# A change to a kernel

A Trainium2 kernel in Tile for eight cores. Each change is traced through the code before it is run; then its result is given, and at the end why.

## The reference

~~~python
import numpy as np
import jax
import jax.numpy as jnp
def _softmax(x, axis=-1):
    return jax.nn.softmax(x, axis=axis)
def _gelu(x):
    return jax.nn.gelu(x, approximate=True)
def _silu(x):
    return jax.nn.silu(x)
def _sigmoid(x):
    return jax.nn.sigmoid(x)
def _layernorm(x, axis=-1, eps=1e-05):
    m = jnp.mean(x, axis=axis, keepdims=True)
    v = jnp.var(x, axis=axis, keepdims=True)
    return (x - m) / jnp.sqrt(v + eps)
def _scatter_add(tgt, idx, src, axis=0):
    return tgt.at[idx].add(src)
def _segment_sum(src, seg, n):
    return jax.ops.segment_sum(src, seg, n)
kernel_name = 'mk_xattn_ffn_d1_seqx_r4_e438a9'
def setup_float32(seed: int=0):
    np.random.seed(seed)
    _w = jnp.asarray
    def _rec_inputs():
        import jax
        import jax.numpy as jnp
        _rk = jax.random.key(0)
        x = -1.394e-06 + 0.9999 * jax.random.normal(jax.random.fold_in(_rk, 1), (8, 512, 256), jnp.float32)
        _lenS = 512 - jax.random.randint(jax.random.fold_in(_rk, 7), (8,), 0, max(1, 512 // 4) + 1, jnp.int32)
        _lenS2 = 512 - jax.random.randint(jax.random.fold_in(_rk, 8), (8,), 0, max(1, 512 // 4) + 1, jnp.int32)
        _ctx_1024P = jax.random.normal(jax.random.fold_in(_rk, 11), (8, 16, 256), jnp.float32)
        _ctx_1024c = jax.random.dirichlet(jax.random.fold_in(_rk, 511), 0.3 * jnp.ones((16,), jnp.float32), (8, 512))
        _ctx_1024t = jnp.einsum('bsk,bkd->bsd', _ctx_1024c, _ctx_1024P)
        _ctx_1024t = _ctx_1024t * jax.lax.rsqrt(jnp.mean(jnp.square(_ctx_1024t)) + 1e-12) * 0.953939
        ctx_1024 = -0.000292821 + 1.00034 * (_ctx_1024t + 0.3 * jax.random.normal(jax.random.fold_in(_rk, 611), (8, 512, 256), jnp.float32))
        return (x, ctx_1024)
    x, ctx_1024 = _rec_inputs()
    def _L0_xattn_setup():
        import jax, jax.numpy as jnp
        import numpy as np
        NUM_HEADS = 16
        D_MODEL = 256
        LN_EPS = 1e-05
        key = jax.random.key(0)
        ks = jax.random.split(key, 10)
        B, S, D = (2, 512, D_MODEL)
        s = 1.0 / np.sqrt(D)
        return {'encoded': jax.random.normal(ks[0], (B, S, D), jnp.float32), 'decoded': jax.random.normal(ks[1], (B, S, D), jnp.float32), 'Wq': jax.random.normal(ks[2], (D, D), jnp.float32) * s, 'bq': jax.random.normal(ks[3], (D,), jnp.float32) * s, 'Wk': jax.random.normal(ks[4], (D, D), jnp.float32) * s, 'bk': jax.random.normal(ks[5], (D,), jnp.float32) * s, 'Wv': jax.random.normal(ks[6], (D, D), jnp.float32) * s, 'bv': jax.random.normal(ks[7], (D,), jnp.float32) * s, 'gamma': jnp.ones((D,), jnp.float32), 'beta': jnp.zeros((D,), jnp.float32)}
    _L0_xattn_all = _L0_xattn_setup()
    _L0_xattn_in = {k: v for k, v in _L0_xattn_all.items() if k in ('Wq', 'bq', 'Wk', 'bk', 'Wv', 'bv', 'gamma', 'beta')}
    del _L0_xattn_all
    def _L0_ffn_setup():
        import jax, jax.numpy as jnp
        import numpy as np
        B, S, H, E = (2, 2048, 256, 8)
        SCALE = 0.5
        key = jax.random.key(0)
        k1, k2 = jax.random.split(key)
        x = jax.random.normal(k1, (B, S, H), dtype=jnp.float32)
        gate_w = jax.random.normal(k2, (E, H), dtype=jnp.float32) * 0.02
        coeff = SCALE * (1.0 + 0.05 * jnp.arange(E, dtype=jnp.float32))
        expert_w = coeff[:, None, None] * jnp.eye(H, dtype=jnp.float32)
        return {'x': x, 'gate_w': gate_w, 'expert_w': expert_w}
    _L0_ffn_all = _L0_ffn_setup()
    _L0_ffn_in = {k: v for k, v in _L0_ffn_all.items() if k in ('gate_w', 'expert_w')}
    del _L0_ffn_all
    return {'x': x, 'ctx_1024': ctx_1024, 'L0_xattn_Wq': _L0_xattn_in['Wq'], 'L0_xattn_bq': _L0_xattn_in['bq'], 'L0_xattn_Wk': _L0_xattn_in['Wk'], 'L0_xattn_bk': _L0_xattn_in['bk'], 'L0_xattn_Wv': _L0_xattn_in['Wv'], 'L0_xattn_bv': _L0_xattn_in['bv'], 'L0_xattn_gamma': _L0_xattn_in['gamma'], 'L0_xattn_beta': _L0_xattn_in['beta'], 'L0_ffn_gate_w': _L0_ffn_in['gate_w'], 'L0_ffn_expert_w': _L0_ffn_in['expert_w']}
def reference_float32(x, ctx_1024, L0_xattn_Wq, L0_xattn_bq, L0_xattn_Wk, L0_xattn_bk, L0_xattn_Wv, L0_xattn_bv, L0_xattn_gamma, L0_xattn_beta, L0_ffn_gate_w, L0_ffn_expert_w):
    import jax
    import jax.numpy as jnp
    def _L0_xattn_ref(encoded, decoded, Wq, bq, Wk, bk, Wv, bv, gamma, beta):
        import jax, jax.numpy as jnp
        import numpy as np
        NUM_HEADS = 16
        D_MODEL = 256
        LN_EPS = 1e-05
        B, Sq, D = decoded.shape
        H = NUM_HEADS
        dh = D // H
        q = decoded @ Wq.T + bq
        k = encoded @ Wk.T + bk
        v = encoded @ Wv.T + bv
        q = q.reshape(B, Sq, H, dh).transpose(0, 2, 1, 3)
        k = k.reshape(B, -1, H, dh).transpose(0, 2, 1, 3)
        v = v.reshape(B, -1, H, dh).transpose(0, 2, 1, 3)
        qk = jnp.einsum('bhqd,bhkd->bhqk', q, k)
        qk = jnp.where(jnp.isnan(qk), -jnp.inf, qk)
        attn = jax.nn.softmax(qk, axis=-1)
        attn = jnp.where(jnp.isnan(attn), 0.0, attn)
        v = jnp.where(jnp.isnan(v), 0.0, v)
        z = jnp.einsum('bhqk,bhkd->bhqd', attn, v)
        z = z.reshape(B, Sq, D)
        x = z + decoded
        mu = jnp.mean(x, axis=-1, keepdims=True)
        var = jnp.var(x, axis=-1, keepdims=True)
        return (x - mu) * jax.lax.rsqrt(var + LN_EPS) * gamma + beta
    def _L0_ffn_ref(x, gate_w, expert_w):
        import jax, jax.numpy as jnp
        import numpy as np
        B, S, H, E = (2, 2048, 256, 8)
        SCALE = 0.5
        scores = jnp.einsum('bsh,eh->bse', x, gate_w)
        chosen = jnp.argmax(scores, axis=-1)
        onehot = jax.nn.one_hot(chosen, gate_w.shape[0], dtype=x.dtype)
        expert_out = jnp.einsum('bsh,efh->bsef', x, expert_w)
        return x + jnp.einsum('bsef,bse->bsf', expert_out, onehot)
    x = x + _L0_xattn_ref(ctx_1024, _layernorm(x, axis=-1), L0_xattn_Wq, L0_xattn_bq, L0_xattn_Wk, L0_xattn_bk, L0_xattn_Wv, L0_xattn_bv, L0_xattn_gamma, L0_xattn_beta)
    x = x + _L0_ffn_ref(_layernorm(x, axis=-1), L0_ffn_gate_w, L0_ffn_expert_w)
    return x
_drawn_inputs = setup_float32
def setup_float32(seed=0):
    import zlib
    import numpy as np
    out = dict(_drawn_inputs(seed))
    spreads = {'L0_xattn_gamma': (1.0, 0.2), 'L0_xattn_beta': (0.0, 0.1)}
    factors = {}
    for name, (base, spread) in spreads.items():
        noise = np.random.default_rng([zlib.crc32(name.encode()), seed]).standard_normal(out[name].shape)
        drawn = base * np.exp(spread * noise) if base else spread * noise
        out[name] = jnp.asarray(drawn.astype(out[name].dtype))
    for name, factor in factors.items():
        out[name] = (out[name] * factor).astype(out[name].dtype)
    return out
def setup_inputs():
    return {k: jnp.asarray(v).astype(jnp.bfloat16) for k, v in setup_float32(0).items()}
def reference(**inputs):
    out = reference_float32(**{k: v.astype(jnp.float32) for k, v in inputs.items()})
    return jax.tree.map(lambda v: v.astype(jnp.bfloat16), out)
~~~

## The kernel

This version passes the check below.

~~~python
from concourse import mybir
BF = mybir.dt.bfloat16
F32 = mybir.dt.float32
I32 = mybir.dt.int32
U32 = mybir.dt.uint32
ALU = mybir.AluOpType
AF = mybir.ActivationFunctionType
def input_shard_spec():
    sp = (("core_a", "core_b", "hbm"), None, None)
    return {"x": sp, "ctx_1024": sp}
def kernel(tc, ins, outs):
    nc = tc.nc
    with (
        tc.sbuf_pool(name="const", bufs=1) as cp,
        tc.sbuf_pool(name="work", bufs=2) as wp,
        tc.sbuf_pool(name="ptile", bufs=8) as pp,
        tc.psum_pool(name="spsum", bufs=2) as sp,
        tc.psum_pool(name="apsum", bufs=1) as ap_,
        tc.psum_pool(name="xpsum", bufs=1) as xp,
        tc.psum_pool(name="mpsum", bufs=2) as mp,
        tc.manual_schedule(),
    ):
        _body(tc, nc, ins, outs[0], cp, wp, pp, sp, ap_, xp, mp)
def _body(tc, nc, ins, out, cp, wp, pp, sp, ap_, xp, mp):
    x, ctx = ins["x"], ins["ctx_1024"]
    x_sb = cp.tile([128, 4, 256], BF, name="x_sb")
    ctxT = cp.tile([128, 2, 512], BF, name="ctxT")
    wkT = cp.tile([128, 2, 256], BF, name="wkT")
    wqT = cp.tile([128, 2, 256], BF, name="wqT")
    wvT = cp.tile([128, 2, 256], BF, name="wvT")
    weT = cp.tile([128, 2, 2048], BF, name="weT")
    rows = cp.tile([1, 3, 256], BF, name="rows")
    gb = cp.tile([128, 2, 256], BF, name="gb")
    gw = cp.tile([8, 256], BF, name="gw")
    xr = x[0].rearrange("(c p) f -> p c f", p=128)
    nc.sync.dma_start(out=x_sb[:, 0, :], in_=xr[:, 0, :])
    nc.scalar.dma_start(out=x_sb[:, 1, :], in_=xr[:, 1, :])
    nc.sync.dma_start_transpose(out=ctxT[:], in_=ctx[0])
    nc.sync.dma_start_transpose(out=wkT[:], in_=ins["L0_xattn_Wk"][:, :])
    nc.sync.dma_start_transpose(out=wqT[:], in_=ins["L0_xattn_Wq"][:, :])
    nc.sync.dma_start_transpose(out=wvT[:], in_=ins["L0_xattn_Wv"][:, :])
    nc.sync.dma_start_transpose(out=weT[:], in_=ins["L0_ffn_expert_w"][:, :, :].rearrange("e f h -> (e f) h"))
    onesm = cp.tile([128, 512], BF, name="onesm")
    ident = cp.tile([128, 128], BF, name="ident")
    negI = cp.tile([128, 128], BF, name="negI")
    iota8 = cp.tile([128, 8], F32, name="iota8")
    iotai = cp.tile([128, 9], I32, name="iotai")
    pbit = cp.tile([128, 1], I32, name="pbit")
    mask = cp.tile([128, 2], F32, name="mask")
    V = cp.tile([128, 4, 16, 32], BF, name="V")
    xb = cp.tile([128, 4, 256], BF, name="xb")
    st1 = cp.tile([128, 4, 6], F32, name="st1")
    mv1 = cp.tile([128, 4, 2], F32, name="mv1")
    rs1 = cp.tile([128, 4], F32, name="rs1")
    xn = cp.tile([128, 4, 256], BF, name="xn")
    KT = cp.tile([128, 2, 512], BF, name="KT")
    QT = cp.tile([128, 2, 2, 512], BF, name="QT")
    xnT = cp.tile([128, 2, 512], BF, name="xnT")
    gT = cp.tile([128, 2, 8], BF, name="gT")
    warm = cp.tile([1, 1], F32, name="warm")
    mhalf = cp.tile([128, 4], F32, name="mhalf")
    nc.vector.memset(onesm[:], 1.0)
    nc.vector.memset(mhalf[:], -0.5)
    nc.scalar.activation(out=warm[:], in_=onesm[0:1, 0:1], func=AF.Exp)
    nc.gpsimd.iota(iotai[:, 8:9], [[0, 1]], base=0, channel_multiplier=1)
    nc.gpsimd.dma_start(out=rows[:, 0, :], in_=ins["L0_xattn_bk"][:].unsqueeze(0))
    nc.gpsimd.affine_select(out=ident[:], in_=onesm[:, 0:128], compare_op=ALU.is_equal, fill=0.0, base=0, pattern=[[-1, 128]], channel_multiplier=1)
    nc.gpsimd.dma_start(out=rows[:, 1, :], in_=ins["L0_xattn_bq"][:].unsqueeze(0))
    nc.gpsimd.dma_start(out=x_sb[:, 2:4, :], in_=xr[:, 2:4, :])
    nc.vector.tensor_scalar(out=pbit[:], in0=iotai[:, 8:9], scalar1=16, scalar2=None, op0=ALU.bitwise_and)
    nc.vector.memset(V[:].rearrange("p a b c -> p (a b c)").bitcast(U32), 0)
    nc.vector.tensor_scalar(out=mask[:, 1:2], in0=pbit[:], scalar1=1.0 / 16.0, scalar2=None, op0=ALU.mult)
    nc.vector.tensor_scalar(out=mask[:, 0:1], in0=pbit[:], scalar1=-1.0 / 16.0, scalar2=1.0, op0=ALU.mult, op1=ALU.add)
    def rstd(dst, var):
        nc.vector.tensor_scalar_add(dst, var, 1e-5)
        nc.gpsimd.tensor_tensor(out=dst, in0=dst, in1=mhalf[:, 0 : dst.shape[1]], op=ALU.pow)
    def ln1a(cs):
        for c in cs:
            nc.vector.bn_stats(st1[:, c, :], x_sb[:, c, :])
        for c in cs:
            nc.vector.bn_aggr(mv1[:, c, :], st1[:, c, :])
        lo, hi = cs[0], cs[-1] + 1
        rstd(rs1[:, lo:hi], mv1[:, lo:hi, 1])
    def ln1b(c):
        nc.vector.tensor_scalar(out=xn[:, c, :], in0=x_sb[:, c, :], scalar1=mv1[:, c, 0:1], scalar2=rs1[:, c : c + 1], op0=ALU.subtract, op1=ALU.mult)
    def dummy(k, n=512):
        ps = sp.tile([128, 1024], F32, name="S")
        for _ in range(k):
            nc.tensor.matmul(ps[:, 0:n], lhsT=onesm[:, 0:128], rhs=onesm[:, 0:n], start=True, stop=True, skip_group_check=True)
    def gates():
        gps = mp.tile([128, 512], F32, name="m")
        for b in range(2):
            nc.tensor.matmul(gps[:, b * 8 : b * 8 + 8], lhsT=gw[:, b * 128 : (b + 1) * 128], rhs=ident[0:8, 0:8], start=True, stop=True, skip_group_check=True)
        nc.vector.tensor_copy(gT[:], gps[:, 0:16].rearrange("p (b e) -> p b e", b=2))
    def proj_bias(ps, i, b, n):
        nc.tensor.matmul(ps[:, 0:n], lhsT=rows[:, i, b * 128 : (b + 1) * 128], rhs=onesm[0:1, 0:n], start=True, stop=False)
    def kproj(ps, b, k0, kn, eng):
        for kb in range(2):
            nc.tensor.matmul(ps[:, 0:kn], lhsT=wkT[:, kb, b * 128 : (b + 1) * 128], rhs=ctxT[:, kb, k0 : k0 + kn], start=False, stop=kb == 1)
        if eng == "act":
            nc.scalar.activation(out=KT[:, b, k0 : k0 + kn], in_=ps[:, 0:kn], func=AF.Copy)
        else:
            nc.vector.tensor_copy(KT[:, b, k0 : k0 + kn], ps[:, 0:kn])
    def xtr(cs):
        n = len(cs) * 128
        ps = xp.tile([128, 2, 256], BF, name="x")
        for i, c in enumerate(cs):
            for kb in range(2):
                nc.tensor.transpose(ps[:, kb, i * 128 : (i + 1) * 128], xn[:, c, kb * 128 : (kb + 1) * 128], ident[:])
        nc.vector.tensor_copy(xnT[:, :, cs[0] * 128 : (cs[-1] + 1) * 128], ps[:, :, 0:n])
    def qproj(ps, b, q0, qn, eng="dve"):
        for kb in range(2):
            nc.tensor.matmul(ps[:, 0:qn], lhsT=wqT[:, kb, b * 128 : (b + 1) * 128], rhs=xnT[:, kb, q0 : q0 + qn], start=False, stop=kb == 1)
        for par in range(2):
            if eng == "both" and par == 0:
                nc.scalar.activation(out=QT[:, b, par, q0 : q0 + qn], in_=ps[:, 0:qn], func=AF.Copy, scale=mask[:, par : par + 1])
            else:
                nc.vector.tensor_scalar(out=QT[:, b, par, q0 : q0 + qn], in0=ps[:, 0:qn], scalar1=mask[:, par : par + 1], scalar2=None, op0=ALU.mult)
    def vproj(kc):
        ps = mp.tile([128, 512], F32, name="m")
        for kb in range(2):
            nc.tensor.matmul(ps[:, 0:256], lhsT=ctxT[:, kb, kc * 128 : (kc + 1) * 128], rhs=wvT[:, kb, :], start=kb == 0, stop=False)
        nc.tensor.matmul(ps[:, 0:256], lhsT=onesm[0:1, 0:128], rhs=rows[:, 2, :], start=False, stop=True)
        nc.vector.tensor_copy(V[:, kc, :, 0:16], ps[:, 0:256].rearrange("p (h d) -> p h d", h=16))
    tiles = [(0, (2 * kp, 2 * kp + 1), qq) for qq in range(4) for kp in range(2)]
    tiles += [(c, (kc,), qh) for c in range(1, 4) for qh in range(2) for kc in range(4)]
    def rhs_cols(t, src):
        c, kcs, qq = t
        if c == 0:
            return src[:, qq * 128 : (qq + 1) * 128]
        return src.rearrange("p (r q) -> p q r", q=16)[:, 8 * qq : 8 * qq + 8, :]
    def qk(t):
        c, kcs, qq = t
        b = c // 2
        S = sp.tile([128, 1024], F32, name="S")
        w = 512 // len(kcs) // 2
        for kk, kc in enumerate(kcs):
            for par in range(2):
                for gi in range(2):
                    g = 2 * (c % 2) + gi
                    o = gi * 512 + (kk * 2 + par) * w
                    dst = S[:, o : o + w]
                    if c:
                        dst = dst.rearrange("p (q r) -> p q r", r=32)
                    nc.tensor.matmul(
                        dst,
                        lhsT=KT[32 * g : 32 * g + 32, b, kc * 128 : (kc + 1) * 128],
                        rhs=rhs_cols(t, QT[32 * g : 32 * g + 32, b, par, :]),
                        start=True, stop=True, skip_group_check=True,
                        tile_position=(32 * g, 0),
                    )
        return S
    def ex(S):
        P = pp.tile([128, 1024], BF, name="P")
        nc.scalar.activation(out=P[:], in_=S[:], func=AF.Exp)
        return P
    def pv(acc, P, t):
        c, kcs, qq = t
        w = 512 // len(kcs) // 2
        for kk, kc in enumerate(kcs):
            for hl in range(4):
                gi, par = hl // 2, hl % 2
                o = gi * 512 + (kk * 2 + par) * w
                nc.tensor.matmul(acc[32 * hl : 32 * hl + 32, qq * w : (qq + 1) * w], lhsT=V[:, kc, 4 * c + hl, :], rhs=P[:, o : o + w], start=kc == 0, stop=kc == 3, tile_position=(0, 32 * hl), skip_group_check=True)
    ctxs = {}
    def zpart(c, acc, h):
        if c not in ctxs:
            ctxs[c] = dict(
                zt=wp.tile([128, 16, 32], F32, name="zt"),
                rec=wp.tile([128, 16], F32, name="rec"),
                y=wp.tile([128, 256], BF, name="y"),
                s1=wp.tile([128, 12], F32, name="s1"),
            )
        d = ctxs[c]
        zt, rec, y, s1 = d["zt"], d["rec"], d["y"], d["s1"]
        q = slice(8 * h, 8 * h + 8)
        f = slice(128 * h, 128 * h + 128)
        if c == 0:
            if h == 0:
                nc.vector.transpose(zt[:], acc[:].rearrange("p (r q) -> p q r", q=16))
        else:
            nc.vector.transpose(zt[:, q, :], acc[:, 256 * h : 256 * h + 256].rearrange("p (q r) -> p q r", r=32))
        nc.vector.reciprocal(rec[:, q], zt[:, q, 16])
        eng = nc.vector if c == 3 else nc.gpsimd
        eng.tensor_tensor(out=zt[:, q, 0:16], in0=zt[:, q, 0:16], in1=rec[:, q].unsqueeze(2).to_broadcast([128, 8, 16]), op=ALU.mult)
        eng.tensor_tensor(out=y[:, f].rearrange("p (q d) -> p q d", d=16), in0=zt[:, q, 0:16], in1=xn[:, c, f].rearrange("p (q d) -> p q d", d=16), op=ALU.add)
    def post(c):
        last = c == 3
        d = ctxs[c]
        y, s1 = d["y"], d["s1"]
        m1 = wp.tile([128, 2], F32, name="m1")
        r1 = wp.tile([128, 1], F32, name="r1")
        for h in range(2):
            nc.vector.bn_stats(s1[:, 6 * h : 6 * h + 6], y[:, 128 * h : 128 * h + 128])
        nc.vector.bn_aggr(m1[:], s1[:])
        rstd(r1[:], m1[:, 1:2])
        t = wp.tile([128, 256], F32, name="t")
        nc.vector.scalar_tensor_tensor(out=t[:], in0=y[:], scalar=m1[:, 0:1], in1=gb[:, 0, :], op0=ALU.subtract, op1=ALU.mult)
        yield
        x2 = wp.tile([128, 256], BF, name="x2")
        sm = wp.tile([128, 1], BF, name="sm")
        with nc.allow_low_precision(reason="row sum feeds a bf16 matmul operand"):
            nc.vector.scalar_tensor_tensor(out=x2[:], in0=t[:], scalar=r1[:], in1=xb[:, c, :], op0=ALU.mult, op1=ALU.add, accum_out=sm[:])
        ps = mp.tile([128, 512], F32, name="m")
        for kb in range(2):
            sl = ps[:, kb * 128 : (kb + 1) * 128]
            nc.tensor.matmul(sl, lhsT=x2[:, kb * 128 : (kb + 1) * 128], rhs=ident[:], start=True, stop=False, skip_group_check=True)
            nc.tensor.matmul(sl, lhsT=sm[:].to_broadcast([128, 128]), rhs=negI[:], start=False, stop=True, skip_group_check=True)
        if not last:
            yield
        x2T = wp.tile([128, 2, 128], BF, name="x2T")
        nc.vector.tensor_copy(x2T[:], ps[:, 0:256].rearrange("p (k q) -> p k q", k=2))
        gps = mp.tile([128, 512], F32, name="m")
        for kb in range(2):
            nc.tensor.matmul(gps[:, 0:8], lhsT=x2T[:, kb, :], rhs=gT[:, kb, :], start=kb == 0, stop=kb == 1)
        s2 = wp.tile([128, 6], F32, name="s2")
        m2 = wp.tile([128, 2], F32, name="m2")
        r2 = wp.tile([128, 1], F32, name="r2")
        nc.vector.bn_stats(s2[:], x2[:])
        nc.vector.bn_aggr(m2[:], s2[:])
        rstd(r2[:], m2[:, 1:2])
        if not last:
            yield
        sc = wp.tile([128, 8], F32, name="sc")
        mx = wp.tile([128, 8], F32, name="mx")
        ix = wp.tile([128, 8], U32, name="ix")
        oh = wp.tile([128, 8], F32, name="oh")
        nc.vector.tensor_copy(sc[:], gps[:, 0:8])
        nc.vector.max(mx[:], sc[:])
        nc.vector.max_index(ix[:], mx[:], sc[:])
        nc.vector.tensor_scalar(out=oh[:], in0=iota8[:], scalar1=ix[:, 0:1], scalar2=None, op0=ALU.is_equal)
        sel = xp.tile([128, 512], F32, name="x")
        nc.tensor.matmul(sel[:, 0:256], lhsT=ident[:], rhs=x2[:], start=True, stop=False)
        accq = []
        def accumulate(stop):
            tmp = accq.pop(0)
            for i in range(2):
                nc.tensor.matmul(sel[:, 0:256], lhsT=ident[:], rhs=tmp[:, i, :], start=False, stop=stop and i == 1)
        for n in range(4):
            if last:
                big = sp.tile([128, 1024], F32, name="S") if n % 2 == 0 else big
                eps_ = big[:, (n % 2) * 512 : (n % 2) * 512 + 512]
            else:
                eps_ = mp.tile([128, 512], F32, name="m")[:]
            for kb in range(2):
                nc.tensor.matmul(eps_, lhsT=x2T[:, kb, :], rhs=weT[:, kb, n * 512 : (n + 1) * 512], start=kb == 0, stop=kb == 1)
            tmp = wp.tile([128, 2, 256], BF, name="tmp%d" % n)
            if last and n % 2 == 1:
                for i in range(2):
                    e = 2 * n + i
                    nc.scalar.activation(out=tmp[:, i, :], in_=eps_[:, i * 256 : (i + 1) * 256], func=AF.Copy, scale=oh[:, e : e + 1])
            else:
                nc.vector.tensor_tensor(out=tmp[:], in0=eps_.rearrange("p (e f) -> p e f", e=2), in1=oh[:, 2 * n : 2 * n + 2].unsqueeze(2).to_broadcast([128, 2, 256]), op=ALU.mult)
            accq.append(tmp)
            if not last:
                if n > 0:
                    accumulate(False)
                yield
        while accq:
            accumulate(len(accq) == 1)
        mr = wp.tile([128, 1], F32, name="mr")
        xq = wp.tile([128, 256], BF, name="xq")
        nc.vector.tensor_tensor(out=mr[:], in0=m2[:, 0:1], in1=r2[:], op=ALU.mult)
        nc.vector.tensor_scalar(out=xq[:], in0=x2[:], scalar1=mr[:], scalar2=None, op0=ALU.subtract)
        if not last:
            yield
        o = wp.tile([128, 256], BF, name="o")
        nc.vector.scalar_tensor_tensor(out=o[:], in0=sel[:, 0:256], scalar=r2[:], in1=xq[:], op0=ALU.mult, op1=ALU.add)
        every = wp.tile([128, 8, 256], BF, name="every")
        with tc.collective(replica_groups=[list(range(8))], shared_outs=[every[:]], sems=1) as cc:
            (recv,) = cc.sems
            cc.remote_dma_broadcast_einops(every[:], o[:], remote_sem=recv, repeat="R p f -> S p R f")
            cc.wait_inc(recv, 16, acquire=[every[:]])
        nc.sync.dma_start(out=out[:, c * 128 : (c + 1) * 128, :].rearrange("r p f -> p r f"), in_=every[:])
    dummy(7)
    ln1a([0])
    kps = mp.tile([128, 512], F32, name="m")
    proj_bias(kps, 0, 0, 256)
    qps = mp.tile([128, 512], F32, name="m")
    proj_bias(qps, 1, 0, 128)
    ln1a([1])
    ln1b(0)
    xtr([0])
    ln1b(1)
    kproj(kps, 0, 0, 256, "act")
    qproj(qps, 0, 0, 128, "both")
    kps = mp.tile([128, 512], F32, name="m")
    proj_bias(kps, 0, 0, 256)
    kproj(kps, 0, 256, 256, "dve")
    S = [qk(tiles[0])]
    nc.gpsimd.dma_start(out=rows[:, 2, :], in_=ins["L0_xattn_bv"][:].unsqueeze(0))
    xtr([1])
    S.append(qk(tiles[1]))
    ln1a([2, 3])
    qps = mp.tile([128, 512], F32, name="m")
    proj_bias(qps, 1, 0, 128)
    qproj(qps, 0, 128, 128)
    nc.gpsimd.dma_start(out=gb[:, 0, :], in_=ins["L0_xattn_gamma"][:].unsqueeze(0).to_broadcast([128, 256]))
    nc.gpsimd.dma_start(out=gb[:, 1, :], in_=ins["L0_xattn_beta"][:].unsqueeze(0).to_broadcast([128, 256]))
    nc.gpsimd.dma_start(out=gw[:], in_=ins["L0_ffn_gate_w"][:, :])
    nc.gpsimd.iota(iotai[:, 0:8], [[1, 8]], base=0, channel_multiplier=0)
    def early():
        ln1b(2)
        ln1b(3)
        vproj(0)
        yield
        xtr([2, 3])
        vproj(1)
        ps = mp.tile([128, 512], F32, name="m")
        proj_bias(ps, 1, 0, 256)
        qproj(ps, 0, 256, 256)
        yield
        nc.vector.memset(V[:, :, :, 16:17], 1.0)
        vproj(2)
        vproj(3)
        yield
        for c in range(4):
            nc.gpsimd.tensor_tensor(out=xb[:, c, :], in0=x_sb[:, c, :], in1=gb[:, 1, :], op=ALU.add)
        nc.vector.tensor_copy(iota8[:], iotai[:, 0:8])
        nc.vector.tensor_scalar(out=negI[:], in0=ident[:], scalar1=-1.0 / 256.0, scalar2=None, op0=ALU.mult)
        yield
        gates()
        yield
        ps = mp.tile([128, 512], F32, name="m")
        proj_bias(ps, 0, 1, 512)
        kproj(ps, 1, 0, 512, "dve")
        yield
        ps = mp.tile([128, 512], F32, name="m")
        proj_bias(ps, 1, 1, 512)
        qproj(ps, 1, 0, 512)
    fillers = [early()]
    def step():
        for g in list(fillers):
            try:
                next(g)
                break
            except StopIteration:
                fillers.remove(g)
    accs = {}
    pend = []
    def drain_pv():
        P, t = pend.pop(0)
        c, kcs, qq = t
        if c not in accs:
            accs[c] = ap_.tile([128, 512], F32, name="acc")
        pv(accs[c], P, t)
        if kcs[-1] == 3:
            if c == 0 and qq == 3:
                zpart(c, accs[c], 0)
                zpart(c, accs[c], 1)
                fillers.append(post(c))
            elif c > 0:
                zpart(c, accs[c], qq)
                if qq == 1:
                    fillers.append(post(c))
    N = len(tiles)
    for n in range(N):
        P = ex(S[n])
        if n == 0:
            step()
        if n + 2 < N:
            S.append(qk(tiles[n + 2]))
        if n >= 4 and n % 2 == 0:
            while pend:
                drain_pv()
        pend.append((P, tiles[n]))
        if n:
            step()
    while pend:
        drain_pv()
    for g in fillers:
        for _ in g:
            pass
~~~

## The check

Each version is built for the chip and then run in the instruction-level simulator with its race detector on. The run must end, and the outputs must be finite and agree with the reference within bounds. A version can fail by a data race, a semaphore race, a deadlock, NaN or inf, wrong values, a read of memory that it has not written, or a refusal by the build. The simulator fills memory that was never written with NaN and refuses most reads of bytes that still belong to an earlier tile. Tile gives a tile its slot at its first write; tiles of one tag take their slots in the order in which the code first writes them, while other ready work may be reordered; a deadlock over slots is found when the kernel is built. The race detector takes semaphore waits and drains, with what follows from them, as order. Queue order serves between TensorE's matmuls and transposes, except in the row-tile case below; on another engine it does not order a compute instruction's write after an earlier compute instruction's read, whatever the distance. It also counts as data races, when nothing orders them, two engines on one PSUM bank and 32-partition quadrant, reads included; two matmuls from different row tiles of one tiling mode into one bank and quadrant; and two Pool instructions in which different Q7 cores both read or both write the same 16 partitions, the cores being counted from each operand's start partition. A wait on an engine's compute instruction covers its earlier compute instructions. Most reads of SBUF or PSUM bytes last written under another tensor's name are refused, padding included.

## Change 1, to the kernel above

~~~diff
--- before.py
+++ after.py
@@ -5,6 +5,7 @@
 U32 = mybir.dt.uint32
 ALU = mybir.AluOpType
 AF = mybir.ActivationFunctionType
+ET = mybir.EngineType
 def input_shard_spec():
     sp = (("core_a", "core_b", "hbm"), None, None)
     return {"x": sp, "ctx_1024": sp}
@@ -14,14 +15,13 @@
         tc.sbuf_pool(name="const", bufs=1) as cp,
         tc.sbuf_pool(name="work", bufs=2) as wp,
         tc.sbuf_pool(name="ptile", bufs=8) as pp,
-        tc.psum_pool(name="spsum", bufs=2) as sp,
+        tc.psum_pool(name="spsum", bufs=3) as sp,
         tc.psum_pool(name="apsum", bufs=1) as ap_,
-        tc.psum_pool(name="xpsum", bufs=1) as xp,
-        tc.psum_pool(name="mpsum", bufs=2) as mp,
-        tc.manual_schedule(),
+        tc.psum_pool(name="mpsum", bufs=1) as mp,
+        tc.manual_schedule(engines={ET.Pool, ET.Activation, ET.SP}),
     ):
-        _body(tc, nc, ins, outs[0], cp, wp, pp, sp, ap_, xp, mp)
-def _body(tc, nc, ins, out, cp, wp, pp, sp, ap_, xp, mp):
+        _body(tc, nc, ins, outs[0], cp, wp, pp, sp, ap_, mp)
+def _body(tc, nc, ins, out, cp, wp, pp, sp, ap_, mp):
     x, ctx = ins["x"], ins["ctx_1024"]
     x_sb = cp.tile([128, 4, 256], BF, name="x_sb")
     ctxT = cp.tile([128, 2, 512], BF, name="ctxT")
@@ -29,7 +29,10 @@
     wqT = cp.tile([128, 2, 256], BF, name="wqT")
     wvT = cp.tile([128, 2, 256], BF, name="wvT")
     weT = cp.tile([128, 2, 2048], BF, name="weT")
-    rows = cp.tile([1, 3, 256], BF, name="rows")
+    rows = cp.tile([1, 2, 16, 2, 16], BF, name="rows")
+    rowv = cp.tile([1, 256], BF, name="rowv")
+    wkD = cp.tile([128, 2, 16, 2, 16], BF, name="wkD")
+    wqD = cp.tile([128, 2, 16, 2, 16], BF, name="wqD")
     gb = cp.tile([128, 2, 256], BF, name="gb")
     gw = cp.tile([8, 256], BF, name="gw")
     xr = x[0].rearrange("(c p) f -> p c f", p=128)
@@ -44,33 +47,28 @@
     ident = cp.tile([128, 128], BF, name="ident")
     negI = cp.tile([128, 128], BF, name="negI")
     iota8 = cp.tile([128, 8], F32, name="iota8")
-    iotai = cp.tile([128, 9], I32, name="iotai")
-    pbit = cp.tile([128, 1], I32, name="pbit")
-    mask = cp.tile([128, 2], F32, name="mask")
+    iotai = cp.tile([128, 8], I32, name="iotai")
     V = cp.tile([128, 4, 16, 32], BF, name="V")
     xb = cp.tile([128, 4, 256], BF, name="xb")
     st1 = cp.tile([128, 4, 6], F32, name="st1")
     mv1 = cp.tile([128, 4, 2], F32, name="mv1")
     rs1 = cp.tile([128, 4], F32, name="rs1")
     xn = cp.tile([128, 4, 256], BF, name="xn")
-    KT = cp.tile([128, 2, 512], BF, name="KT")
-    QT = cp.tile([128, 2, 2, 512], BF, name="QT")
+    KT = cp.tile([128, 4, 512], BF, name="KT")
+    QT = cp.tile([128, 4, 512], BF, name="QT")
     xnT = cp.tile([128, 2, 512], BF, name="xnT")
+    biasc = cp.tile([128, 8], F32, name="biasc")
     gT = cp.tile([128, 2, 8], BF, name="gT")
     warm = cp.tile([1, 1], F32, name="warm")
     mhalf = cp.tile([128, 4], F32, name="mhalf")
     nc.vector.memset(onesm[:], 1.0)
     nc.vector.memset(mhalf[:], -0.5)
     nc.scalar.activation(out=warm[:], in_=onesm[0:1, 0:1], func=AF.Exp)
-    nc.gpsimd.iota(iotai[:, 8:9], [[0, 1]], base=0, channel_multiplier=1)
-    nc.gpsimd.dma_start(out=rows[:, 0, :], in_=ins["L0_xattn_bk"][:].unsqueeze(0))
+    nc.gpsimd.dma_start(out=rows[:, 0], in_=ins["L0_xattn_bk"][:].rearrange("(h d) -> h d", d=16).unsqueeze(1).to_broadcast([16, 2, 16]).unsqueeze(0))
     nc.gpsimd.affine_select(out=ident[:], in_=onesm[:, 0:128], compare_op=ALU.is_equal, fill=0.0, base=0, pattern=[[-1, 128]], channel_multiplier=1)
-    nc.gpsimd.dma_start(out=rows[:, 1, :], in_=ins["L0_xattn_bq"][:].unsqueeze(0))
+    nc.gpsimd.dma_start(out=rows[:, 1], in_=ins["L0_xattn_bq"][:].rearrange("(h d) -> h d", d=16).unsqueeze(1).to_broadcast([16, 2, 16]).unsqueeze(0))
     nc.gpsimd.dma_start(out=x_sb[:, 2:4, :], in_=xr[:, 2:4, :])
-    nc.vector.tensor_scalar(out=pbit[:], in0=iotai[:, 8:9], scalar1=16, scalar2=None, op0=ALU.bitwise_and)
     nc.vector.memset(V[:].rearrange("p a b c -> p (a b c)").bitcast(U32), 0)
-    nc.vector.tensor_scalar(out=mask[:, 1:2], in0=pbit[:], scalar1=1.0 / 16.0, scalar2=None, op0=ALU.mult)
-    nc.vector.tensor_scalar(out=mask[:, 0:1], in0=pbit[:], scalar1=-1.0 / 16.0, scalar2=1.0, op0=ALU.mult, op1=ALU.add)
     def rstd(dst, var):
         nc.vector.tensor_scalar_add(dst, var, 1e-5)
         nc.gpsimd.tensor_tensor(out=dst, in0=dst, in1=mhalf[:, 0 : dst.shape[1]], op=ALU.pow)
@@ -83,85 +81,76 @@
         rstd(rs1[:, lo:hi], mv1[:, lo:hi, 1])
     def ln1b(c):
         nc.vector.tensor_scalar(out=xn[:, c, :], in0=x_sb[:, c, :], scalar1=mv1[:, c, 0:1], scalar2=rs1[:, c : c + 1], op0=ALU.subtract, op1=ALU.mult)
+    def dupw(eng, dst, src, h0, h1):
+        for j in range(2):
+            eng.tensor_copy(dst[:, :, h0:h1, j, :], src[:, :, 16 * h0 : 16 * h1].rearrange("p k (h d) -> p k h d", d=16))
+    def dup(ap, c):
+        return ap[:, 4 * c : 4 * c + 4].rearrange("p h j d -> p (h j d)")
     def dummy(k, n=512):
-        ps = sp.tile([128, 1024], F32, name="S")
+        ps = ap_.tile([128, 512], F32, name="acc")
         for _ in range(k):
             nc.tensor.matmul(ps[:, 0:n], lhsT=onesm[:, 0:128], rhs=onesm[:, 0:n], start=True, stop=True, skip_group_check=True)
+    def biases(bps):
+        for i in range(2):
+            for c in range(4):
+                j = 4 * i + c
+                nc.tensor.matmul(bps[:, j : j + 1], lhsT=dup(rows[:, i], c), rhs=onesm[0:1, 0:1], start=True, stop=True, skip_group_check=True)
+        nc.vector.tensor_copy(biasc[:], bps[:, 0:8])
     def gates():
         gps = mp.tile([128, 512], F32, name="m")
         for b in range(2):
             nc.tensor.matmul(gps[:, b * 8 : b * 8 + 8], lhsT=gw[:, b * 128 : (b + 1) * 128], rhs=ident[0:8, 0:8], start=True, stop=True, skip_group_check=True)
         nc.vector.tensor_copy(gT[:], gps[:, 0:16].rearrange("p (b e) -> p b e", b=2))
-    def proj_bias(ps, i, b, n):
-        nc.tensor.matmul(ps[:, 0:n], lhsT=rows[:, i, b * 128 : (b + 1) * 128], rhs=onesm[0:1, 0:n], start=True, stop=False)
-    def kproj(ps, b, k0, kn, eng):
+    def proj(dst, i, w, src, ps, c, o, n, eng):
         for kb in range(2):
-            nc.tensor.matmul(ps[:, 0:kn], lhsT=wkT[:, kb, b * 128 : (b + 1) * 128], rhs=ctxT[:, kb, k0 : k0 + kn], start=False, stop=kb == 1)
+            nc.tensor.matmul(ps[:, 0:n], lhsT=dup(w[:, kb], c), rhs=src[:, kb, o : o + n], start=kb == 0, stop=kb == 1, skip_group_check=True)
+        bias = biasc[:, 4 * i + c : 4 * i + c + 1]
         if eng == "act":
-            nc.scalar.activation(out=KT[:, b, k0 : k0 + kn], in_=ps[:, 0:kn], func=AF.Copy)
-        else:
-            nc.vector.tensor_copy(KT[:, b, k0 : k0 + kn], ps[:, 0:kn])
-    def xtr(cs):
+            nc.scalar.activation(out=dst[:, c, o : o + n], in_=ps[:, 0:n], func=AF.Identity, bias=bias, scale=1.0)
+        else:
+            nc.vector.tensor_scalar(out=dst[:, c, o : o + n], in0=ps[:, 0:n], scalar1=bias, scalar2=None, op0=ALU.add)
+    def xtr(pool, nm, cs):
         n = len(cs) * 128
-        ps = xp.tile([128, 2, 256], BF, name="x")
+        ps = pool.tile([128, 2, 256], BF, name="xps", tag=nm)
         for i, c in enumerate(cs):
             for kb in range(2):
                 nc.tensor.transpose(ps[:, kb, i * 128 : (i + 1) * 128], xn[:, c, kb * 128 : (kb + 1) * 128], ident[:])
         nc.vector.tensor_copy(xnT[:, :, cs[0] * 128 : (cs[-1] + 1) * 128], ps[:, :, 0:n])
-    def qproj(ps, b, q0, qn, eng="dve"):
+    def vproj(kc, ps):
         for kb in range(2):
-            nc.tensor.matmul(ps[:, 0:qn], lhsT=wqT[:, kb, b * 128 : (b + 1) * 128], rhs=xnT[:, kb, q0 : q0 + qn], start=False, stop=kb == 1)
-        for par in range(2):
-            if eng == "both" and par == 0:
-                nc.scalar.activation(out=QT[:, b, par, q0 : q0 + qn], in_=ps[:, 0:qn], func=AF.Copy, scale=mask[:, par : par + 1])
-            else:
-                nc.vector.tensor_scalar(out=QT[:, b, par, q0 : q0 + qn], in0=ps[:, 0:qn], scalar1=mask[:, par : par + 1], scalar2=None, op0=ALU.mult)
-    def vproj(kc):
-        ps = mp.tile([128, 512], F32, name="m")
-        for kb in range(2):
-            nc.tensor.matmul(ps[:, 0:256], lhsT=ctxT[:, kb, kc * 128 : (kc + 1) * 128], rhs=wvT[:, kb, :], start=kb == 0, stop=False)
-        nc.tensor.matmul(ps[:, 0:256], lhsT=onesm[0:1, 0:128], rhs=rows[:, 2, :], start=False, stop=True)
-        nc.vector.tensor_copy(V[:, kc, :, 0:16], ps[:, 0:256].rearrange("p (h d) -> p h d", h=16))
-    tiles = [(0, (2 * kp, 2 * kp + 1), qq) for qq in range(4) for kp in range(2)]
-    tiles += [(c, (kc,), qh) for c in range(1, 4) for qh in range(2) for kc in range(4)]
-    def rhs_cols(t, src):
-        c, kcs, qq = t
-        if c == 0:
-            return src[:, qq * 128 : (qq + 1) * 128]
-        return src.rearrange("p (r q) -> p q r", q=16)[:, 8 * qq : 8 * qq + 8, :]
+            nc.tensor.matmul(ps, lhsT=ctxT[:, kb, kc * 128 : (kc + 1) * 128], rhs=wvT[:, kb, :], start=kb == 0, stop=False, skip_group_check=True)
+        nc.tensor.matmul(ps, lhsT=onesm[0:1, 0:128], rhs=rowv[:], start=False, stop=True, skip_group_check=True)
+        nc.vector.tensor_copy(V[:, kc, :, 0:16], ps.rearrange("p (h d) -> p h d", h=16))
+    pairs = [(0, (0, 1, 2, 3), qq) for qq in range(4)]
+    pairs += [(c, (2 * kp, 2 * kp + 1), qh) for c in range(1, 4) for qh in range(2) for kp in range(2)]
+    NP = len(pairs)
     def qk(t):
         c, kcs, qq = t
-        b = c // 2
-        S = sp.tile([128, 1024], F32, name="S")
-        w = 512 // len(kcs) // 2
+        S = [sp.tile([128, 1024], F32, name="S") for _ in range(2)]
+        w = 512 // len(kcs)
         for kk, kc in enumerate(kcs):
-            for par in range(2):
-                for gi in range(2):
-                    g = 2 * (c % 2) + gi
-                    o = gi * 512 + (kk * 2 + par) * w
-                    dst = S[:, o : o + w]
-                    if c:
-                        dst = dst.rearrange("p (q r) -> p q r", r=32)
-                    nc.tensor.matmul(
-                        dst,
-                        lhsT=KT[32 * g : 32 * g + 32, b, kc * 128 : (kc + 1) * 128],
-                        rhs=rhs_cols(t, QT[32 * g : 32 * g + 32, b, par, :]),
-                        start=True, stop=True, skip_group_check=True,
-                        tile_position=(32 * g, 0),
-                    )
+            for hl in range(4):
+                o = (hl % 2) * 512 + kk * w
+                dst = S[hl // 2][:, o : o + w]
+                src = QT[32 * hl : 32 * hl + 32, c, :]
+                if c:
+                    dst = dst.rearrange("p (q r) -> p q r", r=32)
+                    src = src.rearrange("p (r q) -> p q r", q=16)[:, 8 * qq : 8 * qq + 8, :]
+                else:
+                    src = src[:, qq * 128 : (qq + 1) * 128]
+                nc.tensor.matmul(dst, lhsT=KT[32 * hl : 32 * hl + 32, c, kc * 128 : (kc + 1) * 128], rhs=src, start=True, stop=True, skip_group_check=True, tile_position=(32 * hl, 0))
         return S
     def ex(S):
         P = pp.tile([128, 1024], BF, name="P")
-        nc.scalar.activation(out=P[:], in_=S[:], func=AF.Exp)
+        nc.scalar.activation(out=P[:], in_=S[:], func=AF.Exp, scale=0.5)
         return P
     def pv(acc, P, t):
         c, kcs, qq = t
-        w = 512 // len(kcs) // 2
+        w = 512 // len(kcs)
         for kk, kc in enumerate(kcs):
             for hl in range(4):
-                gi, par = hl // 2, hl % 2
-                o = gi * 512 + (kk * 2 + par) * w
-                nc.tensor.matmul(acc[32 * hl : 32 * hl + 32, qq * w : (qq + 1) * w], lhsT=V[:, kc, 4 * c + hl, :], rhs=P[:, o : o + w], start=kc == 0, stop=kc == 3, tile_position=(0, 32 * hl), skip_group_check=True)
+                o = (hl % 2) * 512 + kk * w
+                nc.tensor.matmul(acc[32 * hl : 32 * hl + 32, qq * w : (qq + 1) * w], lhsT=V[:, kc, 4 * c + hl, :], rhs=P[hl // 2][:, o : o + w], start=kc == 0, stop=kc == 3, tile_position=(0, 32 * hl), skip_group_check=True)
     ctxs = {}
     def zpart(c, acc, h):
         if c not in ctxs:
@@ -181,17 +170,16 @@
         else:
             nc.vector.transpose(zt[:, q, :], acc[:, 256 * h : 256 * h + 256].rearrange("p (q r) -> p q r", r=32))
         nc.vector.reciprocal(rec[:, q], zt[:, q, 16])
-        eng = nc.vector if c == 3 else nc.gpsimd
+        eng = nc.gpsimd if h == 0 or c < 3 else nc.vector
         eng.tensor_tensor(out=zt[:, q, 0:16], in0=zt[:, q, 0:16], in1=rec[:, q].unsqueeze(2).to_broadcast([128, 8, 16]), op=ALU.mult)
         eng.tensor_tensor(out=y[:, f].rearrange("p (q d) -> p q d", d=16), in0=zt[:, q, 0:16], in1=xn[:, c, f].rearrange("p (q d) -> p q d", d=16), op=ALU.add)
+        nc.vector.bn_stats(s1[:, 6 * h : 6 * h + 6], y[:, f])
     def post(c):
         last = c == 3
         d = ctxs[c]
         y, s1 = d["y"], d["s1"]
         m1 = wp.tile([128, 2], F32, name="m1")
         r1 = wp.tile([128, 1], F32, name="r1")
-        for h in range(2):
-            nc.vector.bn_stats(s1[:, 6 * h : 6 * h + 6], y[:, 128 * h : 128 * h + 128])
         nc.vector.bn_aggr(m1[:], s1[:])
         rstd(r1[:], m1[:, 1:2])
         t = wp.tile([128, 256], F32, name="t")
@@ -201,18 +189,28 @@
         sm = wp.tile([128, 1], BF, name="sm")
         with nc.allow_low_precision(reason="row sum feeds a bf16 matmul operand"):
             nc.vector.scalar_tensor_tensor(out=x2[:], in0=t[:], scalar=r1[:], in1=xb[:, c, :], op0=ALU.mult, op1=ALU.add, accum_out=sm[:])
-        ps = mp.tile([128, 512], F32, name="m")
+        if not last:
+            yield
+        m = mp.tile([128, 512], F32, name="m")
         for kb in range(2):
-            sl = ps[:, kb * 128 : (kb + 1) * 128]
+            sl = m[:, kb * 128 : (kb + 1) * 128]
             nc.tensor.matmul(sl, lhsT=x2[:, kb * 128 : (kb + 1) * 128], rhs=ident[:], start=True, stop=False, skip_group_check=True)
             nc.tensor.matmul(sl, lhsT=sm[:].to_broadcast([128, 128]), rhs=negI[:], start=False, stop=True, skip_group_check=True)
+        x2T = wp.tile([128, 2, 128], BF, name="x2T")
+        nc.vector.tensor_copy(x2T[:], m[:, 0:256].rearrange("p (k q) -> p k q", k=2))
         if not last:
             yield
-        x2T = wp.tile([128, 2, 128], BF, name="x2T")
-        nc.vector.tensor_copy(x2T[:], ps[:, 0:256].rearrange("p (k q) -> p k q", k=2))
-        gps = mp.tile([128, 512], F32, name="m")
+        gps = m[:, 256:264]
         for kb in range(2):
-            nc.tensor.matmul(gps[:, 0:8], lhsT=x2T[:, kb, :], rhs=gT[:, kb, :], start=kb == 0, stop=kb == 1)
+            nc.tensor.matmul(gps, lhsT=x2T[:, kb, :], rhs=gT[:, kb, :], start=kb == 0, stop=kb == 1, skip_group_check=True)
+        sc = wp.tile([128, 8], F32, name="sc")
+        mx = wp.tile([128, 8], F32, name="mx")
+        ix = wp.tile([128, 8], U32, name="ix")
+        oh = wp.tile([128, 8], F32 if last else BF, name="ohl" if last else "oh")
+        nc.vector.tensor_copy(sc[:], gps)
+        nc.vector.max(mx[:], sc[:])
+        nc.vector.max_index(ix[:], mx[:], sc[:])
+        nc.vector.tensor_scalar(out=oh[:], in0=iota8[:], scalar1=ix[:, 0:1], scalar2=None, op0=ALU.is_equal)
         s2 = wp.tile([128, 6], F32, name="s2")
         m2 = wp.tile([128, 2], F32, name="m2")
         r2 = wp.tile([128, 1], F32, name="r2")
@@ -221,51 +219,58 @@
         rstd(r2[:], m2[:, 1:2])
         if not last:
             yield
-        sc = wp.tile([128, 8], F32, name="sc")
-        mx = wp.tile([128, 8], F32, name="mx")
-        ix = wp.tile([128, 8], U32, name="ix")
-        oh = wp.tile([128, 8], F32, name="oh")
-        nc.vector.tensor_copy(sc[:], gps[:, 0:8])
-        nc.vector.max(mx[:], sc[:])
-        nc.vector.max_index(ix[:], mx[:], sc[:])
-        nc.vector.tensor_scalar(out=oh[:], in0=iota8[:], scalar1=ix[:, 0:1], scalar2=None, op0=ALU.is_equal)
-        sel = xp.tile([128, 512], F32, name="x")
-        nc.tensor.matmul(sel[:, 0:256], lhsT=ident[:], rhs=x2[:], start=True, stop=False)
-        accq = []
-        def accumulate(stop):
-            tmp = accq.pop(0)
-            for i in range(2):
-                nc.tensor.matmul(sel[:, 0:256], lhsT=ident[:], rhs=tmp[:, i, :], start=False, stop=stop and i == 1)
-        for n in range(4):
-            if last:
-                big = sp.tile([128, 1024], F32, name="S") if n % 2 == 0 else big
-                eps_ = big[:, (n % 2) * 512 : (n % 2) * 512 + 512]
-            else:
-                eps_ = mp.tile([128, 512], F32, name="m")[:]
-            for kb in range(2):
-                nc.tensor.matmul(eps_, lhsT=x2T[:, kb, :], rhs=weT[:, kb, n * 512 : (n + 1) * 512], start=kb == 0, stop=kb == 1)
-            tmp = wp.tile([128, 2, 256], BF, name="tmp%d" % n)
-            if last and n % 2 == 1:
-                for i in range(2):
-                    e = 2 * n + i
-                    nc.scalar.activation(out=tmp[:, i, :], in_=eps_[:, i * 256 : (i + 1) * 256], func=AF.Copy, scale=oh[:, e : e + 1])
-            else:
-                nc.vector.tensor_tensor(out=tmp[:], in0=eps_.rearrange("p (e f) -> p e f", e=2), in1=oh[:, 2 * n : 2 * n + 2].unsqueeze(2).to_broadcast([128, 2, 256]), op=ALU.mult)
-            accq.append(tmp)
-            if not last:
-                if n > 0:
-                    accumulate(False)
-                yield
-        while accq:
-            accumulate(len(accq) == 1)
         mr = wp.tile([128, 1], F32, name="mr")
         xq = wp.tile([128, 256], BF, name="xq")
+        if last:
+            sel = m[:, 0:256]
+            nc.tensor.matmul(sel, lhsT=ident[:], rhs=x2[:], start=True, stop=False, skip_group_check=True)
+            tmps = []
+            for n in range(4):
+                if n % 2 == 0:
+                    big = sp.tile([128, 1024], F32, name="S")
+                e_ = big[:, (n % 2) * 512 : (n % 2) * 512 + 512]
+                for kb in range(2):
+                    nc.tensor.matmul(e_, lhsT=x2T[:, kb, :], rhs=weT[:, kb, n * 512 : (n + 1) * 512], start=kb == 0, stop=kb == 1)
+                tmp = wp.tile([128, 2, 256], BF, name="tmp%d" % n)
+                if n % 2 == 1:
+                    for i in range(2):
+                        e = 2 * n + i
+                        nc.scalar.activation(out=tmp[:, i, :], in_=e_[:, i * 256 : (i + 1) * 256], func=AF.Copy, scale=oh[:, e : e + 1])
+                else:
+                    nc.vector.tensor_tensor(out=tmp[:], in0=e_.rearrange("p (e f) -> p e f", e=2), in1=oh[:, 2 * n : 2 * n + 2].unsqueeze(2).to_broadcast([128, 2, 256]), op=ALU.mult)
+                tmps.append(tmp)
+            for n, tmp in enumerate(tmps):
+                for i in range(2):
+                    nc.tensor.matmul(sel, lhsT=ident[:], rhs=tmp[:, i, :], start=False, stop=n == 3 and i == 1, skip_group_check=True)
+        else:
+            xm = wp.tile([128, 2, 8, 128], BF, name="xm")
+            for n in range(2):
+                for i in range(4):
+                    e = 4 * n + i
+                    nc.tensor.matmul(m[:, i * 128 : (i + 1) * 128], lhsT=oh[:, e : e + 1].to_broadcast([128, 128]), rhs=ident[:], start=True, stop=True, skip_group_check=True)
+                for kb in range(2):
+                    nc.vector.tensor_tensor(
+                        out=xm[:, kb, 4 * n : 4 * n + 4, :],
+                        in0=m[:].rearrange("p (e q) -> p e q", e=4),
+                        in1=x2T[:, kb, :].unsqueeze(1).to_broadcast([128, 4, 128]),
+                        op=ALU.mult,
+                    )
+                yield
+            sel = m[:, 0:256]
+            for e in range(8):
+                for kb in range(2):
+                    nc.tensor.matmul(sel, lhsT=xm[:, kb, e, :], rhs=weT[:, kb, e * 256 : (e + 1) * 256], start=e == 0 and kb == 0, stop=e == 7 and kb == 1, skip_group_check=True)
+                if e == 3:
+                    yield
+            yield
         nc.vector.tensor_tensor(out=mr[:], in0=m2[:, 0:1], in1=r2[:], op=ALU.mult)
-        nc.vector.tensor_scalar(out=xq[:], in0=x2[:], scalar1=mr[:], scalar2=None, op0=ALU.subtract)
-        if not last:
-            yield
+        if last:
+            nc.vector.tensor_scalar(out=xq[:], in0=x2[:], scalar1=mr[:], scalar2=None, op0=ALU.subtract)
+        else:
+            nc.vector.tensor_scalar(out=xq[:], in0=x2[:], scalar1=r2[:], scalar2=mr[:], op0=ALU.mult, op1=ALU.subtract)
+            nc.vector.tensor_tensor(out=xq[:], in0=xq[:], in1=x2[:], op=ALU.add)
         o = wp.tile([128, 256], BF, name="o")
-        nc.vector.scalar_tensor_tensor(out=o[:], in0=sel[:, 0:256], scalar=r2[:], in1=xq[:], op0=ALU.mult, op1=ALU.add)
+        nc.vector.scalar_tensor_tensor(out=o[:], in0=sel, scalar=r2[:], in1=xq[:], op0=ALU.mult, op1=ALU.add)
         every = wp.tile([128, 8, 256], BF, name="every")
         with tc.collective(replica_groups=[list(range(8))], shared_outs=[every[:]], sems=1) as cc:
             (recv,) = cc.sems
@@ -274,76 +279,78 @@
         nc.sync.dma_start(out=out[:, c * 128 : (c + 1) * 128, :].rearrange("r p f -> p r f"), in_=every[:])
     dummy(7)
     ln1a([0])
-    kps = mp.tile([128, 512], F32, name="m")
-    proj_bias(kps, 0, 0, 256)
-    qps = mp.tile([128, 512], F32, name="m")
-    proj_bias(qps, 1, 0, 128)
+    m0 = mp.tile([128, 512], F32, name="m")
+    biases(m0)
     ln1a([1])
     ln1b(0)
-    xtr([0])
+    dupw(nc.vector, wkD, wkT, 0, 4)
+    xtr(ap_, "acc", [0])
+    dupw(nc.vector, wqD, wqT, 0, 4)
     ln1b(1)
-    kproj(kps, 0, 0, 256, "act")
-    qproj(qps, 0, 0, 128, "both")
-    kps = mp.tile([128, 512], F32, name="m")
-    proj_bias(kps, 0, 0, 256)
-    kproj(kps, 0, 256, 256, "dve")
-    S = [qk(tiles[0])]
-    nc.gpsimd.dma_start(out=rows[:, 2, :], in_=ins["L0_xattn_bv"][:].unsqueeze(0))
-    xtr([1])
-    S.append(qk(tiles[1]))
+    S0 = sp.tile([128, 1024], F32, name="S")
+    proj(KT, 0, wkD, ctxT, S0[:, 0:512], 0, 0, 512, "act")
+    proj(QT, 1, wqD, xnT, S0[:, 512:1024], 0, 0, 128, "dve")
+    S = qk(pairs[0])
+    xtr(ap_, "acc", [1])
+    m1_ = mp.tile([128, 512], F32, name="m")
+    proj(QT, 1, wqD, xnT, m1_, 0, 128, 128, "dve")
+    nc.gpsimd.dma_start(out=rowv[:], in_=ins["L0_xattn_bv"][:].unsqueeze(0))
     ln1a([2, 3])
-    qps = mp.tile([128, 512], F32, name="m")
-    proj_bias(qps, 1, 0, 128)
-    qproj(qps, 0, 128, 128)
+    ln1b(2)
+    ln1b(3)
     nc.gpsimd.dma_start(out=gb[:, 0, :], in_=ins["L0_xattn_gamma"][:].unsqueeze(0).to_broadcast([128, 256]))
     nc.gpsimd.dma_start(out=gb[:, 1, :], in_=ins["L0_xattn_beta"][:].unsqueeze(0).to_broadcast([128, 256]))
     nc.gpsimd.dma_start(out=gw[:], in_=ins["L0_ffn_gate_w"][:, :])
-    nc.gpsimd.iota(iotai[:, 0:8], [[1, 8]], base=0, channel_multiplier=0)
+    dupw(nc.gpsimd, wkD, wkT, 4, 16)
+    dupw(nc.gpsimd, wqD, wqT, 4, 16)
+    nc.gpsimd.iota(iotai[:], [[1, 8]], base=0, channel_multiplier=0)
+    def kq(i, c):
+        ps = mp.tile([128, 512], F32, name="m")
+        if i == 0:
+            proj(KT, 0, wkD, ctxT, ps, c, 0, 512, "dve")
+        else:
+            proj(QT, 1, wqD, xnT, ps, c, 0, 512, "dve")
     def early():
-        ln1b(2)
-        ln1b(3)
-        vproj(0)
-        yield
-        xtr([2, 3])
-        vproj(1)
+        xtr(ap_, "acc", [2, 3])
         ps = mp.tile([128, 512], F32, name="m")
-        proj_bias(ps, 1, 0, 256)
-        qproj(ps, 0, 256, 256)
+        proj(QT, 1, wqD, xnT, ps, 0, 256, 256, "dve")
+        yield
+        ps = mp.tile([128, 512], F32, name="m")
+        vproj(0, ps[:, 0:256])
+        vproj(1, ps[:, 256:512])
         yield
         nc.vector.memset(V[:, :, :, 16:17], 1.0)
-        vproj(2)
-        vproj(3)
-        yield
+        ps = mp.tile([128, 512], F32, name="m")
+        vproj(2, ps[:, 0:256])
+        vproj(3, ps[:, 256:512])
+        yield
+        kq(0, 1)
+        yield
+        kq(1, 1)
         for c in range(4):
             nc.gpsimd.tensor_tensor(out=xb[:, c, :], in0=x_sb[:, c, :], in1=gb[:, 1, :], op=ALU.add)
-        nc.vector.tensor_copy(iota8[:], iotai[:, 0:8])
+        nc.vector.tensor_copy(iota8[:], iotai[:])
         nc.vector.tensor_scalar(out=negI[:], in0=ident[:], scalar1=-1.0 / 256.0, scalar2=None, op0=ALU.mult)
         yield
         gates()
         yield
-        ps = mp.tile([128, 512], F32, name="m")
-        proj_bias(ps, 0, 1, 512)
-        kproj(ps, 1, 0, 512, "dve")
-        yield
-        ps = mp.tile([128, 512], F32, name="m")
-        proj_bias(ps, 1, 1, 512)
-        qproj(ps, 1, 0, 512)
+        for c in (2, 3):
+            for i in range(2):
+                kq(i, c)
+                yield
     fillers = [early()]
     def step():
         for g in list(fillers):
             try:
                 next(g)
-                break
             except StopIteration:
                 fillers.remove(g)
     accs = {}
-    pend = []
-    def drain_pv():
-        P, t = pend.pop(0)
-        c, kcs, qq = t
+    def do_pv(k, Ps):
+        c, kcs, qq = pairs[k]
         if c not in accs:
             accs[c] = ap_.tile([128, 512], F32, name="acc")
-        pv(accs[c], P, t)
+        pv(accs[c], Ps, pairs[k])
         if kcs[-1] == 3:
             if c == 0 and qq == 3:
                 zpart(c, accs[c], 0)
@@ -353,21 +360,20 @@
                 zpart(c, accs[c], qq)
                 if qq == 1:
                     fillers.append(post(c))
-    N = len(tiles)
-    for n in range(N):
-        P = ex(S[n])
-        if n == 0:
-            step()
-        if n + 2 < N:
-            S.append(qk(tiles[n + 2]))
-        if n >= 4 and n % 2 == 0:
-            while pend:
-                drain_pv()
-        pend.append((P, tiles[n]))
-        if n:
-            step()
-    while pend:
-        drain_pv()
-    for g in fillers:
-        for _ in g:
-            pass
+    Ps = {}
+    for k in range(NP):
+        P0 = ex(S[0])
+        nS = qk(pairs[k + 1]) if k + 1 < NP else None
+        P1 = ex(S[1])
+        Ps[k] = (P0, P1)
+        S = nS
+        if k == 2:
+            do_pv(0, Ps[0])
+            do_pv(1, Ps[1])
+        elif k > 2:
+            do_pv(k - 1, Ps[k - 1])
+        step()
+        step()
+    do_pv(NP - 1, Ps[NP - 1])
+    while fillers:
+        step()
~~~

### Trace

1. The diff, in order.
- Pools: `spsum` 3 slots of two banks, `apsum` 1, `mpsum` 1, no `xpsum`; `manual_schedule` now names only Pool, Activation and SP.
- Tiles: `rows` becomes [1,2,16,2,16]; `rowv`, `wkD`, `wqD` and `biasc` are new; `mask` and `pbit` go; KT and QT become [128,4,512].
- The bias DMAs duplicate each head's 16 values.
- Helpers: `dupw`, `dup`, `biases`, `proj`; `xtr` and `dummy` take tag "acc"; `vproj` takes a slice.
- `qk`, `ex` and `pv` use pairs of S and P tiles, with scale 0.5.
- `zpart` and `post`: `bn_stats` moves, one `m` bank serves everything but the last tile's expert products, non-last tiles use `xm`.
- Prologue, `early`, `step` and the main loop are rewritten.

2. Space. PSUM is 3·2 + 1 + 1 = 8 banks, which is exactly what exists. SBUF growth is small: `wkD` and `wqD` 2 KiB each, `xm` 2·8·128·2 = 4 KiB twice. That is far from the limit.

3. Does duplication keep the logits right? `dup(w[:, kb], c)` yields 128 columns (h, j, d), so partition 32·hl+16·j+d holds head 4c+hl, element d, in both halves. Contraction over 32 rows gives 2·q·k, and `scale=0.5` undoes it. The bias DMA view [1,16,2,16] has the same order. `biases` forms `bps[:, j:j+1]` with j = 4i+c, and `proj` reads `biasc[:, 4*i+c]`. These agree. The N=1 matmuls each set start, which clears bits but leaves finished data, as the Trainium skill's PSUM page states. Every `wkD`/`wqD` byte has a writer: heads 0–3 by vector, 4–15 by gpsimd, both j.

4. Legality. The Identity activation has an fp32 [128,1] bias; the vector `tensor_scalar` with a pointer add reads PSUM and writes SBUF. Pool copies SBUF to SBUF only. The new `tensor_tensor` into `xm` has one PSUM input. In `xq`, both pointer scalars `r2` and `mr` are fp32. `oh` is BF16 where it feeds a matmul and fp32 (`ohl`) where it is a scale.

5. Do row tiles share a bank in `qk`? `S[hl // 2]` with `(hl % 2) * 512` gives hl=0,1,2,3 one bank each; all kk of one hl stay there. Columns: c=0 has w=128, kk 0..3; c>0 has w=256, kk 0..1; both fill 512, so `ex` reads no unwritten column. `pv` uses the same offsets. A reused slot waits for the previous `ex`, so a different hl in an old bank is ordered.

6. S slots. S0 is tile 1 (slot 0), pair 0 takes tiles 2 and 3. At k=0 `ex(S[0])` precedes `qk(pairs[1])`: tile 4 takes S0's slot after the KT and QT evacuations, tile 5 takes tile 2's slot after that `ex`. At k=1, tile 6 takes tile 3's slot after `ex(S[1])`, tile 7 tile 4's. No Activation instruction waits on one queued behind it. After k=15, `post(3)` takes two S tiles, all earlier ones read. P has 8 slots: six are filled before `do_pv(0)` at k=2, and pair 4 at k=4 needs pair 0's slots, already read.

7. Could the single `m` slot deadlock between `early` and `post`? `step()` runs twice per k and advances every filler. `early` takes steps 1 to 10, the last `kq(1,3)` at k=4. `post(0)` is appended at k=4 by `do_pv(3)`; steps 9 and 10 are its `t` and `x2` parts, and it first writes `m` at step 11. It ends at step 17 (k=8) with `o`. `post(1)` starts in that same step behind it and takes `m` at step 19. `post(2)` runs steps 25 to 33; in step 33 it finishes before `post(3)` begins, whose `m` comes at step 34. Lifetimes never interleave. "acc" goes dummy, xtr 0, xtr 1, xtr 2–3, then `accs[0]` at k=2, also in sequence.

8. Producers before readers. `qk(pairs[1])` reads QT columns 128–255, from `m1_` earlier. `qk(pairs[2])` at k=1 reads 256–383, from step 1. `qk(pairs[4])` at k=3 needs KT and QT of c=1, steps 4 and 5. `qk(pairs[8])` at k=7 needs c=2, steps 7 and 8; c=3 comes at 9 and 10. `do_pv(0)` at k=2 needs V, complete at step 3, ones included. `gT`, `negI`, `iota8`, `xb` (steps 5, 6) precede step 9. All close.

9. Does sharing one `m` bank collide or lose sums? The `gps` matmuls at 256:264 need `x2T`, hence the copy that read 0:256. The one-hot matmuls need `oh`, hence the `sc` copy. The last tile's `sel` start writes 0:256 while `sc` might be read at 256:264; Tile serializes two engines on one bank within a tensor. `vproj(1)` next to the copy of half 0 closes the same way. Each start in `m` follows a finished group.

10. With TensorE no longer manual, could `pv` for qq=1, kc=0 start before qq=0, kc=2 finishes and clear its bits in the shared quadrant? Columns are disjoint, so plain data overlap would not order them. The Tile description gives two TensorE instructions in one bank "queue order only", which reads as keeping their order. Moreover the later P comes behind the earlier in Activation order, and V is due earlier. This leaves a small possibility of wrong sums.

11. Arithmetic of the new tail. `oh[:, e]` broadcast as lhsT against `ident` gives out[m,q] = oh[q,e]; `xm` is then centred x2T masked by expert, and 16 matmuls with `weT[:, kb, e*256:...]` give the chosen expert's output. `xq` = x2·r2 − mu·r2 + x2, so `o` = r2·sel + LN(x2) + x2, the reference. The last tile keeps x2 in `sel` and subtracts only `mr`. The extra bf16 rounding is of output size.

12. `zpart`: c=3, h=0 goes to Pool, h=1 to vector, separate halves of `y` and `zt`; `bn_stats` on `y[:, f]` follows its writer by Tile's tracking. All Pool operands start at partition 0, so cores keep their own partitions. The collective block is unchanged, though reached under a partly automatic schedule.

13. Weighing: no certain fault appears. The riskiest access is the accumulating bank under automatic TensorE order; the bank tracking of TensorE pairs and the P order close it. The forecast is a pass.

Verdict before the run: it passes the check (chance of passing: 80 in 100).

### Result

The version passed the check.

## Why change 1 passed

A near version gave wrong values:

~~~text
AssertionError: relative error 1.230992e-01 > 2e-2
assert 0.12309923441985071 < 0.02
~~~

From that version to this one:

~~~diff
--- before.py
+++ after.py
@@ -244,22 +244,24 @@
                     nc.tensor.matmul(sel, lhsT=ident[:], rhs=tmp[:, i, :], start=False, stop=n == 3 and i == 1, skip_group_check=True)
         else:
-            sel = m[:, 256:512]
-            for n in range(4):
-                ohb = m[:, 0:256]
-                for i in range(2):
-                    e = 2 * n + i
-                    nc.tensor.matmul(ohb[:, i * 128 : (i + 1) * 128], lhsT=oh[:, e : e + 1].to_broadcast([128, 128]), rhs=ident[:], start=True, stop=True, skip_group_check=True)
-                xm = wp.tile([128, 2, 2, 128], BF, name="xm")
-                nc.vector.tensor_tensor(
-                    out=xm[:],
-                    in0=ohb.rearrange("p (e q) -> p e q", e=2).unsqueeze(1).to_broadcast([128, 2, 2, 128]),
-                    in1=x2T[:].unsqueeze(2).to_broadcast([128, 2, 2, 128]),
-                    op=ALU.mult,
-                )
-                for i in range(2):
-                    e = 2 * n + i
-                    for kb in range(2):
-                        nc.tensor.matmul(sel, lhsT=xm[:, kb, i, :], rhs=weT[:, kb, e * 256 : (e + 1) * 256], start=e == 0 and kb == 0, stop=e == 7 and kb == 1, skip_group_check=True)
+            xm = wp.tile([128, 2, 8, 128], BF, name="xm")
+            for n in range(2):
+                for i in range(4):
+                    e = 4 * n + i
+                    nc.tensor.matmul(m[:, i * 128 : (i + 1) * 128], lhsT=oh[:, e : e + 1].to_broadcast([128, 128]), rhs=ident[:], start=True, stop=True, skip_group_check=True)
+                for kb in range(2):
+                    nc.vector.tensor_tensor(
+                        out=xm[:, kb, 4 * n : 4 * n + 4, :],
+                        in0=m[:].rearrange("p (e q) -> p e q", e=4),
+                        in1=x2T[:, kb, :].unsqueeze(1).to_broadcast([128, 4, 128]),
+                        op=ALU.mult,
+                    )
                 yield
+            sel = m[:, 0:256]
+            for e in range(8):
+                for kb in range(2):
+                    nc.tensor.matmul(sel, lhsT=xm[:, kb, e, :], rhs=weT[:, kb, e * 256 : (e + 1) * 256], start=e == 0 and kb == 0, stop=e == 7 and kb == 1, skip_group_check=True)
+                if e == 3:
+                    yield
+            yield
         nc.vector.tensor_tensor(out=mr[:], in0=m2[:, 0:1], in1=r2[:], op=ALU.mult)
         if last:
~~~

The easiest place to break is the single `m` bank in `post`, which serves the transposes, the gate scores, the one-hot broadcasts and the sum `sel`. The PSUM page of the Trainium skill gives the rule. On trn2 a matmul with start clears the written-bits of the whole 2 KiB bank in the quadrants it writes, and the next matmul without start then overwrites its columns instead of adding. The data stay and no error is raised.

The passing version runs all eight one-hot matmuls (`start=True`) and copies their product into `xm` before `sel = m[:, 0:256]` opens. Its 16 matmuls then follow with one start, `start=e == 0 and kb == 0`, and no other start hits the bank until `stop`.

The near version kept `sel = m[:, 256:512]` open over four trips while each trip wrote `ohb = m[:, 0:256]` with two starts in the same bank. Columns were disjoint, but the bits were shared. In trips 1 to 3 the first `sel` matmul therefore overwrote the earlier sum, so after `n = 3` only experts 6 and 7 remained. Rows routed to experts 0 to 5 lost their expert term in tiles 0 to 2. That fits the finite error 0.123 against 0.02.

The trace in hindsight. Its forecast holds, and so does the reading in steps 10 and 13. Step 9 decided it with "Each start in `m` follows a finished group": all one-hot groups close before `sel` opens, and the last tile's expert products go to S banks. It gave this one sentence and did not run the `xm` loop. The counts of steps 6 and 7 hold: `early` fills steps 1 to 10, `post(0)` steps 9 to 17, `post(1)` 17 to 25, `post(2)` 25 to 33, and `post(3)` first writes `m` at 34. Steps 10 and 13 took the bank tracking to keep TensorE pairs in the `acc` bank in the code's order. It gives them queue order only, which keeps that order without a wait, and the pass fits this reading.

To carry over. When groups are packed into one PSUM bank, check that no matmul with start lands in that bank and quadrant while another group there is still accumulating, even in other columns.
